# A change to a kernel

A Trainium2 kernel in raw Bass. Each change is traced through the code before it is run; then its result is given, and at the end why.

## The inputs

From the reference program:

~~~python
kernel_name = 'mk_macaron_d1_jaxref_r8_966d9e'
~~~

The reference program's inputs, by name, type and shape:

~~~text
L0_attn_hidden_states: float32 [16, 256, 128]
L0_attn_Wq: float32 [128, 128]
L0_attn_Wk: float32 [128, 128]
L0_attn_Wv: float32 [128, 128]
L0_attn_Wb: float32 [128, 4]
L0_attn_conv_q_w: float32 [128, 4]
L0_attn_conv_k_w: float32 [128, 4]
L0_attn_conv_v_w: float32 [128, 4]
L0_attn_ms_w3: float32 [128, 3]
L0_attn_ms_w15: float32 [128, 15]
L0_attn_ms_w31: float32 [128, 31]
L0_attn_kernel_mix_w: float32 [96, 32]
L0_attn_channel_mixer_w: float32 [128, 128]
L0_attn_fusion_w1: float32 [140, 256]
L0_attn_fusion_b1: float32 [256]
L0_attn_fusion_w2: float32 [256, 12]
L0_attn_fusion_b2: float32 [12]
L0_attn_o_norm_w: float32 [32]
L0_attn_Wo: float32 [128, 128]
L0_ffn_gate_w: float32 [8, 128]
L0_ffn_wi_gate: float32 [8, 512, 128]
L0_ffn_wi_up: float32 [8, 512, 128]
L0_ffn_wo: float32 [8, 128, 512]
~~~

## The kernel

This version passes the check below. Parts that the changes do not touch are left out, as marked.

~~~python
from contextlib import ExitStack
import numpy as np
import concourse.bass as bass
from concourse import mybir
F32 = mybir.dt.float32
F32R = mybir.dt.float32r
BF16 = mybir.dt.bfloat16
U32 = mybir.dt.uint32
ALU = mybir.AluOpType
ACT = mybir.ActivationFunctionType
AX = mybir.AxisListType
P = 128
BATCH, SEQ, D = 16, 256, 128
H, DH = 4, 32
CHUNK = 32
NT = BATCH * SEQ // P
# ... lines 17 to 21 left out
E, TOPK, F = 8, 2, 512
# ... lines 23 to 34 left out
GRP = 8
# ... lines 36 to 43 left out
NGRP = NT // GRP
# ... lines 45 to 89 left out
class Memory:
    def __init__(self, nc, ctx):
        self.nc, self.ctx = nc, ctx
    def sb(self, name, shape, dt=F32):
        return self.ctx.enter_context(self.nc.sbuf_tensor(name, list(shape), dt))
    def ps(self, name, shape, dt=F32):
        return self.ctx.enter_context(self.nc.psum_tensor(name, list(shape), dt))
    def sem(self, name):
        return self.ctx.enter_context(self.nc.semaphore(name))
# ... lines 99 to 208 left out
            last = pool.tensor_tensor(k.lag_lo[:, at, :], self.full[:, at, :], k.lag_hi[:, at, :], ALU.subtract)
            if n + 3 < PASSES:
                yield
        last.then_inc(folded, 1)
        pool.wait_ge(folded, 8)
        yield
class Steps:
    def __init__(self, eng, sem, base=0):
        self.eng, self.sem, self.base, self.n = eng, sem, base, 0
    def done(self, ins):
        self.n += 1
        ins.then_inc(self.sem, 1)
        self.eng.wait_ge(self.sem, self.base + self.n)
def scatter(pool, k, io, j, sent):
    pool.indirect_dma_start(io.queue, bass.IndirectOffsetOnAxis(ap=k.slot[:, j, 1:2], axis=0),
                            k.xn[:, j, :], None, bounds_check=SLOTS - 1, oob_is_err=False).then_inc(sent, 16)
def line_up(pool, k, io, j):
    pool.indirect_dma_start(io.line, bass.IndirectOffsetOnAxis(ap=k.slot[:, j, 0:1], axis=0),
                            k.wide[:, j, :], None, bounds_check=SLOTS - 1, oob_is_err=False).then_inc(k.lined, 16)
def gather(pool, table, index, dst, got):
    pool.indirect_dma_start(dst, None, table, bass.IndirectOffsetOnAxis(ap=index, axis=0)).then_inc(got, 16)
def table_rows(table, g):
    return table[1 + g * GRP * P:1 + (g + 1) * GRP * P, :].rearrange("(n p) d -> p n d", p=P)
def pick_rows(pool, table, k, q, dst, begin, end, got):
    for s in range(begin, end):
        gather(pool, table, k.inv[:, q * CT + s:q * CT + s + 1], dst[:, s, :], got[s] if q % E == 0 else got)
def find_spots(dve, link, place, base, lane):
    link(dve.tensor_scalar(base, place, -(P - 1) / 2.0, ROUND, ALU.add, ALU.add))
    link(dve.tensor_scalar(base, base, -ROUND, None, ALU.add))
    link(dve.tensor_tensor(lane, place, base, ALU.subtract))
def mark_spots(dve, link, k, g, base, lane, by_lane, by_base, spots, marked):
    dve.tensor_tensor(by_lane, bc(k.spots[:, S_LANE:S_LANE + P].unsqueeze(1), [P, GRP, P]),
                      bc(lane.unsqueeze(2), [P, GRP, P]), ALU.is_equal)
    link(dve.tensor_tensor(by_base, bc(k.spots[:, S_BASE:S_BASE + NL].unsqueeze(1), [P, GRP, NL]),
                           bc(base.unsqueeze(2), [P, GRP, NL]), ALU.is_equal))
    dve.tensor_scalar(spots[:, :, 0, :], by_base, k.spots[:, S_ROW:S_ROW + 1], None, ALU.mult)
    dve.tensor_tensor(spots[:, :, 1, :], by_base,
                      bc(k.spots[:, S_TILE + g * GRP:S_TILE + (g + 1) * GRP].unsqueeze(2), [P, GRP, NL]),
                      ALU.mult).then_inc(marked, 1)
def add_up(pool, io, token, src, stored):
    pool.indirect_dma_start(io.out, bass.IndirectOffsetOnAxis(ap=token, axis=0), src, None,
                            bounds_check=NTOK + SPARE - 1, oob_is_err=True, compute_op=ALU.add).then_inc(stored, 16)
def replace(pool, io, token, src, stored):
    pool.indirect_dma_start(io.out, bass.IndirectOffsetOnAxis(ap=token, axis=0), src, None,
                            bounds_check=NTOK + SPARE - 1, oob_is_err=True).then_inc(stored, 16)
def deliver(pool, io, token, src, stored):
    pool.indirect_dma_start(io.token, bass.IndirectOffsetOnAxis(ap=token, axis=0), src, None,
                            bounds_check=NTOK - 1, oob_is_err=False).then_inc(stored, 16)
def route(nc, io, keep, raw):
    k = keep
    with ExitStack() as ctx:
        m = Memory(nc, ctx)
        sem = lambda s: m.sem("r1_" + s)
        sb = lambda s, shape, dt=F32: m.sb("r1_" + s, shape, dt)
        stat, mv = sb("stat", [P, GRP, 6]), sb("mv", [P, GRP, 2])
        std, rstd, offset = sb("std", [P, NT]), sb("rstd", [P, NT]), sb("offset", [P, NT])
        level, spread = sb("level", [P, NT]), sb("spread", [P, NT])
        xT = sb("xT", [P, GRP * P])
        logit = sb("logit", [P, GRP, E])
        top, index = sb("top", [P, NT, 8]), [sb(f"index{i}", [P, GRP, 8], U32) for i in range(2)]
        hot = sb("hot", [P, GRP, TOPK, E], BF16)
        seen = [sb(f"seen{i}", [P, 1, TOPK * E], BF16) for i in range(2)]
        more = sb("more", [P, TOPK * E])
        prod, pos = sb("prod", [P, GRP * TOPK, E]), sb("pos", [P, GRP, TOPK])
        place, valid = sb("place", [P, NT, TOPK]), sb("valid", [P, NT, TOPK])
        warm = sb("warm", [P, 2 * P], BF16)
        gap, ratio, share = sb("gap", [P, NT]), sb("ratio", [P, NT]), sb("share", [P, NT, TOPK])
        base, lane, found = sb("base", [P, GRP]), sb("lane", [P, GRP]), sb("found", [P, NL])
        by_lane, by_base = sb("by_lane", [P, GRP, P], BF16), sb("by_base", [P, GRP, NL], BF16)
        spots = sb("spots", [P, GRP, 2, NL], BF16)
        tri = sb("tri", [P, 2 * P])
        ptr = m.ps("r1_ptr", [P, 2, 512])
        pidle = m.ps("r1_pidle", [P, 512])
        plog = [m.ps(f"r1_plog{i}", [P, 512]) for i in range(2)]
        ppos, plist, pbase = (m.ps("r1_" + n, [P, 512]) for n in ("ppos", "plist", "pbase"))
        chain = sem("chain")
        xgot, cleared, cgot, wiped = [sem(f"xgot{i}") for i in range(NGRP)], sem("cleared"), sem("cgot"), sem("wiped")
        sgot, later = sem("sgot"), sem("later")
        summed, centred = sem("summed"), sem("centred")
        varied, rooted, factored, normed = sem("varied"), sem("rooted"), sem("factored"), sem("normed")
# ... lines 289 to 295 stand in the diff
        block = ctx.enter_context(nc.Block(no_gpsimd_drain=True))
        @block.sync
        def _(sp):
            x = io.x.rearrange("(n p) d -> p n d", p=P)
            def keep_rows(g):
                sp.wait_ge(normed, g + 1)
                sp.dma_start(table_rows(io.table, g), k.xn[:, own(g), :]).then_inc(k.tabled, 16)
            sp.dma_start(k.x[:, own(0), :], x[:, own(0), :]).then_inc(xgot[0], 16)
            sp.dma_start(k.const[:], io.const).then_inc(cgot, 16)
            sp.dma_start(k.gate[:], io.gate).then_inc(cgot, 16)
            sp.dma_start(tri[:], io.tri).then_inc(cgot, 16)
            for g in range(1, NGRP):
                sp.dma_start(k.x[:, own(g), :], x[:, own(g), :]).then_inc(xgot[g], 16)
            sp.wait_ge(wiped, 4)
            clear(sp, io.queue, CLEARS, raw.blank, cleared)
            sp.dma_start(k.spots[:], io.spots).then_inc(sgot, 16)
            load_expert(sp, io, k.w, 0, later)
            for dst, src in raw.mix_loads(io):
                sp.dma_start(dst, src).then_inc(mgot, 16)
            loads = raw.loads(io, k)
            for dst, src in loads:
                sp.dma_start(dst, src).then_inc(later, 16)
            sp.dma_start(io.rows[SLOTS:SLOTS + 1, :], raw.blank[0:1, 0:D]).then_inc(later, 16)
            sp.dma_start(io.table[0:1, :], raw.blank[0:1, 0:ROW]).then_inc(k.tabled, 16)
            keep_rows(0)
            keep_rows(1)
            keep_rows(2)
            keep_rows(3)
            sp.wait_ge(later, 16 * (len(loads) + 2))
        @block.vector
        def _(dve):
            steps = Steps(dve, chain)
            link = steps.done
            def first_statistics():
                dve.wait_ge(xgot[0], 16)
                for j in range(GRP):
                    last = dve.bn_stats(stat[:, j, :], k.x[:, j, :])
                link(last)
                for j in range(GRP):
                    last = dve.bn_aggr(mv[:, j, :], stat[:, j, :])
                last.then_inc(varied, 1)
            def centre():
                dve.wait_ge(summed, 1)
                dve.scalar_tensor_tensor(k.gate[:], plist[:, 0:E], -1.0 / D, k.gate[:], ALU.mult, ALU.add).then_inc(centred, 1)
            def factor(g):
                dve.wait_ge(rooted, g + 1)
                link(dve.reciprocal(rstd[:, own(g)], std[:, own(g)]))
                if g:
                    dve.tensor_tensor(offset[:, own(g)], level[:, own(g)], rstd[:, own(g)], ALU.mult).then_inc(factored, 1)
                else:
                    dve.scalar_tensor_tensor(offset[:, own(g)], mv[:, :, 0], -1.0, rstd[:, own(g)],
# ... lines 347 to 352 stand in the diff
                link(last)
                for j in range(GRP):
                    last = dve.max_index(index[g % 2][:, j, :], top[:, g * GRP + j, :], logit[:, j, :])
                last.then_inc(ranked, 1)
            def one_hot(g):
                dve.wait_ge(ranked, g + 1)
                link(dve.tensor_tensor(
                    hot[:], bc(k.const[:, C_IOTA:C_IOTA + E].unsqueeze(1).unsqueeze(1), [P, GRP, TOPK, E]),
                    bc(index[g % 2][:, :, 0:TOPK].unsqueeze(3), [P, GRP, TOPK, E]), ALU.is_equal))
                dve.sem_inc(counted, 1)
            def tally(g):
                link(dve.tensor_reduce(more[:], hot[:].rearrange("p a b c -> p (b c) a"), AX.X, ALU.add))
                link(dve.tensor_tensor(k.count[:], k.count[:], more[:], ALU.add))
                dve.tensor_copy(seen[(g + 1) % 2][:, 0, :], k.count[:])
            def assign(g):
                dve.wait_ge(placed, g + 1)
                link(dve.tensor_tensor(prod[:], ppos[:, 0:GRP * TOPK * E].rearrange("p (a b) -> p a b", b=E),
                                       hot[:].rearrange("p a b c -> p (a b) c"), ALU.mult))
                link(dve.tensor_reduce(pos[:].rearrange("p a b -> p (a b)"), prod[:], AX.X, ALU.add))
                dve.tensor_scalar(valid[:, own(g), :], pos[:], float(CAP), None, ALU.is_lt)
                link(dve.scalar_tensor_tensor(place[:, own(g), :], index[g % 2][:, :, 0:TOPK], float(CAP), pos[:],
                                              ALU.mult, ALU.add))
                link(dve.scalar_tensor_tensor(place[:, own(g), :], place[:, own(g), :], -float(SLOTS), valid[:, own(g), :],
                                              ALU.add, ALU.mult))
                dve.tensor_scalar(k.slot[:, own(g), :], place[:, own(g), :], float(SLOTS), None, ALU.add).then_inc(slotted, 1)
            def mark(g):
                if not g:
                    dve.wait_ge(sgot, 16)
                find_spots(dve, link, place[:, own(g), 0], base[:], lane[:])
                behind(dve, listed, g)
                mark_spots(dve, link, k, g, base[:], lane[:], by_lane[:], by_base[:], spots[:], marked)
            dve.memset(warm[:], 0.0).then_inc(warmed, 1)
            for i, eps in enumerate((LN_EPS, L2_EPS, RMS_EPS)):
                last = dve.memset(k.eps[:, i:i + 1], eps)
            last.then_inc(warmed, 1)
            dve.memset(seen[0][:], 0.0)
            dve.memset(k.slot[:], 0)
            dve.memset(k.xn[:, :, D + 1:ROW], 0.0)
            link(dve.memset(k.count[:], 0.0))
            first_statistics()
            centre()
            dve.wait_ge(cgot, 48)
            dve.tensor_copy(k.upper[:], tri[:, 0:P])
            dve.tensor_copy(k.ones[:], tri[:, P:2 * P])
            dve.tensor_copy(k.xn[:, :, D], k.const[:, C_TOKEN:C_TOKEN + NT])
            factor(0)
            rank(0)
            one_hot(0)
            tally(0)
            rank(1)
            assign(0)
            one_hot(1)
            tally(1)
            factor(1)
            mark(0)
            assign(1)
            rank(2)
            one_hot(2)
            tally(2)
            factor(2)
            mark(1)
            assign(2)
            rank(3)
            factor(3)
            one_hot(3)
            mark(2)
            link(dve.tensor_tensor(gap[:], top[:, :, 1], top[:, :, 0], ALU.subtract))
            dve.tensor_tensor(gap[:], gap[:], rstd[:], ALU.mult).then_inc(gapped, 1)
            assign(3)
            mark(3)
            dve.wait_ge(listed, NGRP)
            link(dve.tensor_copy(found[:], plist[:, 0:NL]))
            dve.tensor_tensor(k.inv[:], found[:], plist[:, NL:2 * NL], ALU.add).then_inc(indexed, 1)
            dve.wait_ge(based, 1)
            dve.tensor_copy(raw.base[:].rearrange("p a b -> p (a b)"), pbase[:, 0:3 * D])
            dve.wait_ge(powered, 1)
            link(dve.tensor_scalar(gap[:], ratio[:], 1.0, None, ALU.add))
            link(dve.reciprocal(share[:, :, 0], gap[:]))
            link(dve.tensor_tensor(share[:, :, 1], share[:, :, 0], ratio[:], ALU.mult))
            dve.scalar_tensor_tensor(k.share[:], share[:], 0.5, valid[:], ALU.mult, ALU.mult)
        @block.scalar
        def _(act):
            def root(g):
                if g:
                    act.wait_ge(squared, g)
                    act.activation(std[:, own(g)], spread[:, own(g)], ACT.Sqrt, bias=k.eps[:, 0:1],
                                   scale=1.0 / D).then_inc(rooted, 1)
                else:
# ... lines 441 to 449 stand in the diff
                                          accum_out=spread[:, j:j + 1])
                last.then_inc(squared, 1)
            def normalise(g):
                act.wait_ge(factored, g + 1)
                for j in range(g * GRP, (g + 1) * GRP):
                    last = act.activation(k.xn[:, j, 0:D], k.x[:, j, :], ACT.Identity, bias=offset[:, j:j + 1],
                                          scale=rstd[:, j:j + 1])
                last.then_inc(normed, 1)
            def keep(g):
                for n in range(2):
                    act.wait_ge(turned, g * 2 + n + 1)
                    act.activation(xT[:, n * 512:n * 512 + 512], ptr[:, n, :], ACT.Copy).then_inc(evac, 1)
            act.wait_ge(warmed, 2)
            act.activation(ratio[:, 0:3], k.eps[:], ACT.Sqrt)
# ... lines 464 to 480 stand in the diff
        @block.tensor
        def _(pe):
            def turn(g):
                pe.wait_ge(xgot[g], 16)
                for n in range(2):
                    behind(pe, evac, 2 * g + n - 1 if g else 0)
                    for j in range(4):
                        mm = pe.transpose(ptr[:, n, j * P:j * P + P], k.x[:, g * GRP + n * 4 + j, :],
                                          k.const[:, C_ID:C_ID + P])
                    mm.then_inc(turned, 1)
            def score(g):
                if not g:
# ... lines 493 to 507 stand in the diff
                pe.matmul(ppos[:, 0:GRP * TOPK * E], k.upper[:], flat, start=True, stop=False)
                for j in range(GRP - 1):
                    pe.matmul(ppos[:, (j + 1) * TOPK * E:GRP * TOPK * E], k.ones[:],
                              bc(flat[:, j:j + 1, :], [P, GRP - 1 - j, TOPK * E]), start=False, stop=False)
                pe.matmul(ppos[:, 0:GRP * TOPK * E], k.ones[:], bc(seen[g % 2][:], [P, GRP, TOPK * E]),
                          start=False, stop=True).then_inc(placed, 1)
            def list_spots(g):
                pe.wait_ge(marked, g + 1)
                for j in range(GRP):
                    at = g * GRP + j
                    mm = pe.matmul(plist[:, 0:2 * NL], by_lane[:, j, :], spots[:, j, :, :].rearrange("p t a -> p (t a)"),
                                   start=(at == 0), stop=(at == NT - 1))
                mm.then_inc(listed, 1)
            pe.wait_ge(warmed, 1)
            for _ in range(24):
                pe.matmul(pidle[:, 0:2 * P], warm[:, 0:P], warm[:], start=True, stop=True)
            pe.wait_ge(cgot, 48)
            pe.matmul(plist[:, 0:E], tri[:, P:2 * P], k.gate[:], start=True, stop=True).then_inc(summed, 1)
            keep_clock(pe, k, pidle, 4)
            for g in range(2):
# ... lines 528 to 543 stand in the diff
            count(2)
            keep_clock(pe, k, pidle, 12)
            list_spots(2)
            count(3)
# ... lines 548 to 554 stand in the diff
        def _(pool):
            pool.memset(raw.blank[:], 0.0).then_inc(wiped, 1)
            pool.memset(raw.mixT[:], 0.0).then_inc(wiped, 1)
            pool.memset(raw.w1s[:], 0.0).then_inc(wiped, 1)
            pool.memset(raw.w1t[:], 0.0).then_inc(wiped, 1)
            pool.wait_ge(cleared, 16 * CLEARS)
            for j in range(EARLY):
                if j % GRP == 0:
                    pool.wait_ge(normed, j // GRP + 1)
                    pool.wait_ge(slotted, j // GRP + 1)
                scatter(pool, k, io, j, k.queued[0])
            pool.wait_ge(indexed, 1)
            pool.wait_ge(k.tabled, 16 * (NGRP + 1))
            pick_rows(pool, io.table, k, 0, first_rows(k, ROW), 0, OPEN_TILES, k.first)
        return range(chain.num, listed.num + 1)
def first_rows(k, width):
    return k.first_rows[:, 0:CT * width].rearrange("p (s d) -> p s d", d=width)
def keep_clock(pe, k, bank, count):
    ident = k.const[:, C_ID:C_ID + P].bitcast(BF16)
    for _ in range(count):
        pe.matmul(bank[:, 0:2 * P], ident[:, 0:P], ident, start=True, stop=True)
def clear_part(sp, table, n, blank, done):
    flat = table.rearrange("(p r) d -> p (r d)", p=P)
    step = blank.shape[1]
    end = min((n + 1) * step, flat.shape[1])
    sp.dma_start(flat[:, n * step:end], blank[:, 0:end - n * step]).then_inc(done, 16)
def clear(sp, table, parts, blank, done):
    flat = table.rearrange("(p r) d -> p (r d)", p=P)
    size = flat.shape[1] // parts
    for n in range(parts):
        sp.dma_start(flat[:, n * size:(n + 1) * size], blank[:, 0:size]).then_inc(done, 16)
def load_expert(sp, io, w, e, got):
    sp.dma_start(w[:].rearrange("p a b -> p (a b)"), io.wexp[bass.ds(e * P, P), :]).then_inc(got, 16)
def experts(nc, io, keep, name, raw=None, spent=None):
    k = keep
    with ExitStack() as ctx:
        m = Memory(nc, ctx)
        sem = lambda s: m.sem(f"{name}_{s}")
        sb = lambda s, shape, dt=F32: m.sb(f"{name}_{s}", shape, dt)
        w = [k.w, sb("expert1", [P, 3, F])]
        width = ROW if raw else WIDE
        xs = [first_rows(k, width)] + [sb(f"xs{i}", [P, CT, width])[:] for i in range(1, NX)]
        token = sb("token", [P, TOPK * E, CT], U32)
        factor = None if raw else sb("factor", [P, TOPK * E, CT])
        xhi, xlo = ([sb(f"x{n}{i}", [P, CAP], F32R) for i in range(2)] for n in ("hi", "lo"))
        whi, wlo = ([sb(f"w{n}{i}", [P, 2, F], F32R) for i in range(2)] for n in ("hi", "lo"))
        sg = [sb(f"sg{i}", [P, HALF]) for i in range(2)]
        hid = [sb(f"hid{i}", [P, FT, CAP]) for i in range(2)]
        NR = 4
        rows = [sb(f"rows{i}", [P, CT, D]) for i in range(NR)]
        pt, po = m.ps(f"{name}_pt", [P, 2, 512]), m.ps(f"{name}_po", [P, 2, 512])
        pg = [m.ps(f"{name}_pg{i}", [P, 512]) for i in range(2)]
        pu = [m.ps(f"{name}_pu{i}", [P, 512]) for i in range(2)]
        wgot, dgot = [sem(f"wgot{i}") for i in range(2)], [sem(f"dgot{i}") for i in range(2)]
        xgot = [sem(f"xgot{i}") for i in range(NX)]
        picked = k.picked
        turned, evac, gued, silued, hidden = sem("turned"), sem("evac"), sem("gued"), sem("silued"), sem("hidden")
        rounded, wsplit, xsplit = sem("rounded"), sem("wsplit"), sem("xsplit")
        if raw:
            folded, blanked, emptied = sem("folded"), sem("blanked"), sem("emptied")
        downed, rready, indexed = sem("downed"), sem("rready"), sem("indexed")
        stored = [[sem(f"stored{i}") for i in range(NR)], k.delivered] if raw else k.stored
        first = k.first if raw else [sem(f"opened{i}") for i in range(2)]
        FIRST_PART = OPEN_TILES * P
        queued = k.queued[0 if raw else 1]
        block = ctx.enter_context(nc.Block(no_gpsimd_drain=True))
        NQ = TOPK * E
        NB = 2 * FT
        DOWN_AT = (2, 3, 4, 5, 6)
        ROWS_AT = lambda q: (2, 4) if q else (6, 7)
        TURN_AT = lambda q: 1 if q else 5
        REST_AT = 1
        SPLIT_AT = (3, 5)
        EVAC_AT = (3, 4, 5, 6, 7)
        LAST = NQ - 1
        LINE_PARTS = 4
        LINED = E if raw else 1
        SENT_WITH = (0, 0, 0, 1, 3, 3, 3, 4)
        FETCHED_WITH = (3, 3, 3, 3, 3, 1, 0, 0)
        BY_TOKEN = (1,) if raw else (0, 1)
# ... lines 635 to 723 left out
        def _(pe):
            def turn(q, part):
                if q >= LINED:
                    pe.wait_ge(xgot[q % NX], rows_got(q))
                elif q:
                    pe.wait_ge(picked[q % NX], rows_got(q))
                behind(pe, xsplit, 2 * q - 1 + part if q else 0)
                for s in range(OPEN_TILES if part else 0, CT if part else OPEN_TILES):
                    if not q and (raw or s in (0, OPEN_TILES)):
                        pe.wait_ge(first[s if raw else part], 16)
                    at = s % OPEN_TILES * P
                    mm = pe.transpose(pt[:, part, at:at + P], rows_of(q)[:, s, 0:D], k.const[:, C_ID:C_ID + P])
                    if s == OPEN_TILES - 1 or s == CT - 1:
                        mm.then_inc(turned, 1)
                    if raw and not q and not part:
                        keep_clock(pe, k, pu[1], 3)
            def down(tile):
                q, s = divmod(tile, CT)
                par = q % 2
                if s == 0:
                    pe.wait_ge(hidden, NB * q + (NB if q < LAST else FT))
                    behind(pe, dgot[par], 16 * (q // 2))
                if q == LAST and s == 2:
                    pe.wait_ge(hidden, NB * q + NB)
                behind(pe, rready, tile - 1)
# ... lines 749 to 752 left out
            def gate_up(q, n):
                par = q % 2
                c, f = divmod(n, FT)
                behind(pe, hidden, NB * q + n - 1)
# ... lines 757 to 763 left out
            if not raw:
                keep_clock(pe, k, pu[1], 96)
            turn(0, 0)
            keep_clock(pe, k, pu[1], 4 if raw else 10)
            for q in range(NQ):
                pe.wait_ge(wsplit, 2 * q + 2)
                for n in range(NB):
# ... lines 771 to 773 left out
                    if not q and n == REST_AT:
                        turn(0, 1)
                    if n == TURN_AT(q) and q + 1 < NQ:
                        turn(q + 1, 0)
                        turn(q + 1, 1)
# ... lines 779 to 785 left out
        def _(act):
            def high_rows(q, part):
                act.wait_ge(turned, 2 * q + part + 1)
                cols = slice(FIRST_PART, CAP) if part else slice(0, FIRST_PART)
                act.activation(xhi[q % 2][:, cols], pt[:, part, 0:cols.stop - cols.start], ACT.Copy).then_inc(evac, 1)
            def high(q, i):
# ... lines 792 to 794 left out
                act.activation(whi[par][:, i, :], w[par][:, i, :], ACT.Copy).then_inc(rounded, 1)
# ... lines 796 to 926 left out
def behind(eng, sem, value):
    if value > 0:
        eng.wait_ge(sem, value)
def substitute(eng, link, nmat, inv, prod, first, last, left=0, right=CHUNK):
    for j in range(max(first, left), last):
        own = slice(left, min(j + 1, right))
# ... lines 933 to 938 left out
def attention(nc, io, keep, spent):
    k = keep
# ... lines 941 to 947 left out
    with ExitStack() as ctx:
        m = Memory(nc, ctx)
        sem = lambda s: m.sem("a_" + s)
# ... lines 951 to 1013 left out
        projected, bprojected, silued, tanhed, squared, sumsq, measured = (
            sem(n) for n in ("projected", "bprojected", "silued", "tanhed", "squared", "sumsq", "measured"))
# ... lines 1016 to 1029 left out
        rvaried, rrooted, rnormed, rturned, revac, scored, read_scores = (
            sem(n) for n in ("rvaried", "rrooted", "rnormed", "rturned", "revac", "scored", "read_scores"))
# ... lines 1032 to 1049 left out
        def _(sp):
# ... lines 1051 to 1067 left out
            for a in range(NGRP):
# ... lines 1069 to 1074 left out
                for half in range(HALVES):
                    behind(sp, zdone, 6 * a + 3 * half - 1)
# ... lines 1077 to 1087 left out
        def _(pool):
            def fetch(a, first=0, last=GRP):
                behind(pool, combined, a)
# ... lines 1091 to 1172 left out
        def _(pe):
            ident = k.const[:, C_ID:C_ID + P]
            def turn(a, halves=(0, 1)):
                for b in halves:
                    if a or b:
                        pe.wait_ge(normed, a + 1)
                    else:
                        pe.wait_ge(half_normed, 1)
                    behind(pe, zkept, 6 * (a - 1) + 3 - b if a else 0)
                    for j in range(4):
                        mm = pe.transpose(pz[:, b, j * P:j * P + P], k.xn[:, a * GRP + b * 4 + j, 0:D], ident)
                    mm.then_inc(turned, 1)
# ... lines 1185 to 1191 left out
            def keys(a, at, count):
                for i in range(at, min(at + count, KEYS)):
                    if i < 24:
                        b, step = divmod(i, 12)
                        if i == 6 and not a:
                            turn(0, (1,))
                        if i == 12 and not a:
                            keep_clock(pe, k, pp[:, 0, :], 3)
# ... lines 1200 to 1217 left out
                return min(at + count, KEYS)
            def values(a, at, count):
                for i in range(at, min(at + count, VALUES)):
# ... lines 1221 to 1227 left out
                return min(at + count, VALUES)
            def scales(q, at, count):
                a, half = divmod(q, 2)
                for i in range(at, min(at + count, SCALES)):
# ... lines 1232 to 1257 left out
                return min(at + count, SCALES)
            def lengths(a, b):
                pe.wait_ge(squared, 2 * a + b + 1)
                if not b:
                    behind(pe, mskept, 2 * a - 1)
# ... lines 1263 to 1269 left out
            def turn_values(g, half):
                if half:
                    pe.wait_ge(vkept, 2 * g + 1)
                else:
                    behind(pe, posread, g)
# ... lines 1275 to 1277 left out
            def gram(a, j):
                if not a:
                    pe.wait_ge(silued, 4)
                elif j == 0:
                    pe.wait_ge(silued, UNITS * a + 4)
                    behind(pe, ukept, 2 * a)
                    behind(pe, wkept, 2 * a)
# ... lines 1285 to 1295 left out
            def solve(g, half):
# ... lines 1297 to 1299 left out
                else:
# ... lines 1301 to 1303 left out
                    behind(pe, oscaled, 2 * g)
                    behind(pe, crossed, 2 * g)
# ... lines 1306 to 1335 left out
            def update(g, n):
                if n:
                    pe.wait_ge(subbed, 7 * g + n)
                else:
                    pe.wait_ge(ukept, 2 * g + 1)
                    behind(pe, okept, 2 * g)
                    behind(pe, crossed, 2 * g - 1)
# ... lines 1343 to 1369 left out
            def channels(q):
# ... lines 1371 to 1374 left out
                else:
                    behind(pe, okept, q - 1)
# ... lines 1377 to 1445 left out
            def route_score(r, first=0, last=GRP):
# ... lines 1447 to 1453 left out
                if last == GRP:
                    mm.then_inc(scored, 1)
# ... lines 1456 to 1466 left out
            def idle(g, count):
                if g == NGRP - 1:
                    keep_clock(pe, k, pz[:, 1, :], count)
            def stage(g):
# ... lines 1471 to 1518 left out
                filler = lambda count: scales(2 * a, part, count) if ahead else 0
# ... lines 1520 to 1548 left out
                if g + 2 < NGRP:
                    turn(g + 2)
# ... lines 1551 to 1566 left out
            keep_clock(pe, k, pp[:, 0, :], 56)
            turn(0, (0,))
            keep_clock(pe, k, pp[:, 0, :], 9)
# ... lines 1570 to 1580 left out
        def _(dve):
# ... lines 1582 to 1607 left out
            def normalise(a, mv, std, rstd, rooted, normed, first=0, end=GRP):
                dve.wait_ge(rooted, a + 1)
                if not first:
                    link(dve.reciprocal(rstd[:], std[:]))
                for j in range(first, end):
                    last = dve.tensor_scalar(k.xn[:, a * GRP + j, 0:D], tile(a, j), mv[:, j, 0:1], rstd[:, j:j + 1],
                                             ALU.subtract, ALU.mult)
                if end == GRP:
                    last.then_inc(normed, 1)
# ... lines 1617 to 1726 left out
            def means(q):
# ... lines 1728 to 1731 left out
                behind(dve, meanturned, q)
# ... lines 1733 to 1784 left out
            def pick(r):
                dve.wait_ge(scored, r + 1)
# ... lines 1787 to 1797 left out
            def one_hot(r):
# ... lines 1799 to 1803 left out
                if r + 1 < NGRP:
                    link(dve.tensor_reduce(more[:], hot[:].rearrange("p a b c -> p (b c) a"), AX.X, ALU.add))
                    link(dve.tensor_tensor(k.count[:], k.count[:], more[:], ALU.add))
                    link(dve.tensor_copy(seen[(r + 1) % 2][:, 0, :], k.count[:]))
# ... lines 1808 to 1847 left out
            def odd(g, n):
                a, r = g + 1, g - 1
                ahead, here, past, later = a < NGRP, g >= 0, r >= 0, g + 2 < NGRP
                if past and n == 0:
                    normalise(r, rmv, rstd1, rrstd, rrooted, rnormed)
# ... lines 1853 to 1887 left out
                if later and here and n == 5:
                    normalise(g + 2, mv, std, rstd, rooted, normed)
# ... lines 1890 to 1955 left out
            link(dve.memset(k.count[:], 0.0))
# ... lines 1957 to 1980 left out
        def _(act):
# ... lines 1982 to 1989 left out
            def normalise_rows(a):
                act.wait_ge(leveled, 1)
                for j in range(GRP):
                    last = act.activation(k.xn[:, a * GRP + j, 0:D], k.x[:, a * GRP + j, :], ACT.Identity,
                                          bias=offset[:, j:j + 1], scale=rstd[:, j:j + 1])
                last.then_inc(normed, 1)
            def high_rows(a, b):
                act.wait_ge(turned, 2 * a + b + 1)
                act.activation(xhi[a % 2][:, 2 * b:2 * b + 2, PAD:PAD + SEQ],
                               pz[:, b, :].rearrange("p (s l) -> p s l", s=2), ACT.Copy).then_inc(xhigh, 1)
            by_seq = lambda ap, b: ap[:, :, 2 * b:2 * b + 2, :].rearrange("p n s c -> p s n c")
            bank = lambda b: pz[:, b, :].rearrange("p (s n c) -> p s n c", s=2, n=NCH)
            def silu_keys(a, b):
                act.wait_ge(projected, UNITS * a + b + 1)
                if not b:
                    behind(act, kkept, a)
                act.activation(by_seq(kq[:, 1, :, :, :], b), bank(b), ACT.Silu).then_inc(silued, 1)
            def tanh_betas(a, b):
                act.wait_ge(bprojected, 2 * a + b + 1)
                raw = low[:].rearrange("p a b -> p (a b)").rearrange("p (n s c) -> p n s c", n=NCH, s=SEQS)
                act.activation(by_seq(raw, b), bank(b), ACT.Tanh, scale=0.5).then_inc(tanhed, 1)
# ... lines 2011 to 2017 left out
            def silu_queries(a, b):
# ... lines 2019 to 2022 left out
                behind(act, sumsq, 2 * a + b)
                act.activation(sq[:], part[:, :, 2 * b:2 * b + 2, :], ACT.Square).then_inc(squared, 1)
            def silu_values(a, unit):
                b = 1 - unit
                act.wait_ge(projected, UNITS * a + unit + 5)
                if not unit:
                    behind(act, vready, a)
                act.activation(by_seq(v32, b), bank(b), ACT.Silu).then_inc(silued, 1)
                act.wait_ge(silued, UNITS * a + unit + 5)
                act.activation(vhi[:, 2 * b:2 * b + 2, LAGS - 1:LAGS - 1 + SEQ].rearrange("p s (n c) -> p s n c", n=NCH),
                               by_seq(v32, b), ACT.Copy).then_inc(vhigh, 1)
            def keep_values(g, half):
                act.wait_ge(vturned, 2 * g + half + 1)
                if not half:
                    behind(act, mixed, 2 * g)
                act.activation(v[:, half * HCH:half * HCH + HCH, :].rearrange("p n d -> p (n d)"), pp[:, 0, :],
                               ACT.Copy).then_inc(vkept, 1)
# ... lines 2040 to 2043 left out
            def keep_u(g, half):
                act.wait_ge(solved, 2 * g + half + 1)
                for i, part in enumerate(halves_of(g, U_AT(g))):
                    n = half * HCH + i * (HCH // 2)
                    last = act.activation(u[:, n:n + HCH // 2, :, :].rearrange("p n s d -> p (n s) d"), part, ACT.Copy)
                last.then_inc(ukept, 1)
            def keep_part(q, kind, first, end, delay):
                head, at = slice(first * DH, end * DH), q % 2 * HCH
                raw = pz[head, 0 if kind == Z_NEAR else 1, :].rearrange("p (s n c) -> p n s c", s=SEQS, n=HCH)
                last = act.activation(z[kind][head, at:at + HCH, :, delay:], raw[:, :, :, 0:CHUNK - delay], ACT.Copy)
                if delay:
                    over = HCH - q % 2
                    last = act.activation(z[kind][head, at + 1:at + over + 1, :, 0:delay],
                                          raw[:, 0:over, :, CHUNK - delay:], ACT.Copy)
                return last
            def keep_apart(q):
                act.wait_ge(zdone, 3 * q + 1)
                behind(act, chaned, q)
# ... lines 2062 to 2064 left out
            def keep_stacked(q):
                act.wait_ge(zdone, 3 * q + 2)
                behind(act, chaned, q)
# ... lines 2068 to 2070 left out
            def keep_near(q):
                act.wait_ge(zdone, 3 * q + 3)
                behind(act, chaned, q)
                keep_part(q, Z_NEAR, ROWS - 1, ROWS, SPILL)
                keep_part(q, Z_NEAR, 0, ROWS - 1, 0).then_inc(zkept, 1)
            def keep_scales(q):
                act.wait_ge(chaned, q + 1)
                behind(act, mixed, q - 2)
                act.activation(ms[q % 3][:].rearrange("p n d -> p (n d)"), pp[:, 1, :], ACT.Copy).then_inc(mskept, 1)
            def keep_means(q):
                act.wait_ge(meanturned, q + 1)
                behind(act, hidden, 2 * q)
                act.activation(meanT[:].rearrange("p n s c -> p (n s c)"), pp[0:STACK, 1, :], ACT.Copy,
                               scale=1.0 / DH).then_inc(meankept, 1)
            def gelu(q, f):
                act.wait_ge(hidden, 2 * q + f + 1)
                behind(act, gated, q)
                behind(act, scored, q // 2)
# ... lines 2089 to 2098 left out
            def root_mix(q):
                act.wait_ge(summed, q + 1)
                act.activation(ors[:], oss[:], ACT.Sqrt, bias=k.eps[:, 2:3], scale=1.0 / DH).then_inc(orooted, 1)
            def keep_mixture(q):
                act.wait_ge(oturned, q + 1)
                behind(act, done, q)
                act.activation(oT[:].rearrange("p s n c -> p n s c"),
                               mixback[q % 2].rearrange("p (n s c) -> p n s c", n=HCH, s=SEQS),
                               ACT.Copy).then_inc(okept, 1)
# ... lines 2108 to 2110 left out
            def route_keep(r, half):
                act.wait_ge(rturned, 2 * r + half + 1)
                bank = pz[:, 0, :] if r == NGRP - 1 and not half else pp[:, 0, :]
                act.activation(x2T[:, half * 512:half * 512 + 512], bank, ACT.Copy).then_inc(revac, 1)
# ... lines 2115 to 2209 left out
            for j in range(OWN):
                rest = act.activation(k.xn[:, last * GRP + j, 0:D], k.x[:, last * GRP + j, :], ACT.Identity,
                                      bias=offset[:, j:j + 1], scale=rrstd[:, j:j + 1])
            rest.then_inc(rnormed, 1)
            route_power(last)
class Kept:
    def __init__(self, m):
# ... lines 2217 to 2228 left out
        self.count = m.sb("count", [P, TOPK * E])
# ... lines 2230 to 2245 left out
class Dram:
    def __init__(self, nc, arrays):
# ... lines 2248 to 2253 left out
        self.tri = given("tri")
# ... lines 2255 to 2266 left out
def program(nc, io):
    with ExitStack() as ctx:
        keep = Kept(Memory(nc, ctx))
        with ExitStack() as first:
            raw = Raw(Memory(nc, first))
            spent = route(nc, io, keep, raw)
            spent = experts(nc, io, keep, "e1", raw, spent)
        attention(nc, io, keep, spent)
        experts(nc, io, keep, "e2")
# ... lines 2276 to 2284 left out
def layouts(inputs):
# ... lines 2286 to 2289 left out
    out = {
        "x": at("hidden_states").reshape(BATCH * SEQ, D),
        "const": shape_constants(), "tri": count_constants(), "spots": spot_constants(),
# ... lines 2293 to 2314 left out
~~~

## The check

Each version is built for the chip and then run in the instruction-level simulator with its race detector on. The run must end, and the outputs must be finite and agree with the reference within bounds. A version can fail by a data race, a semaphore race, a deadlock, NaN or inf, wrong values, a read of memory that it has not written, or a refusal by the build. The simulator fills memory that was never written with NaN and refuses most reads of bytes that still belong to an earlier tile.

## Change 1, to the kernel above

~~~diff
--- before.py
+++ after.py
@@ -289,7 +289,7 @@
         turned, evac, scored, gapped, powered = (sem(n) for n in ("turned", "evac", "scored", "gapped", "powered"))
         ranked, counted, placed, slotted = sem("ranked"), sem("counted"), sem("placed"), sem("slotted")
         mgot, based, warmed, indexed = sem("mgot"), sem("based"), sem("warmed"), sem("indexed")
-        totalled, levelled, squared = sem("totalled"), sem("levelled"), sem("squared")
+        levelled, squared = sem("levelled"), sem("squared")
         marked, listed = sem("marked"), sem("listed")
         def own(g):
             return slice(g * GRP, (g + 1) * GRP)
@@ -347,6 +347,9 @@
                                              ALU.mult, ALU.mult).then_inc(factored, 1)
             def rank(g):
                 dve.wait_ge(scored, g + 1)
+                if g:
+                    dve.tensor_scalar(level[:, own(g)], plog[g % 2][:, GRP * E:GRP * E + GRP], -1.0 / D, None,
+                                      ALU.mult).then_inc(levelled, 1)
                 link(dve.tensor_copy(logit[:].rearrange("p a b -> p (a b)"), plog[g % 2][:, 0:GRP * E]))
                 for j in range(GRP):
                     last = dve.max(top[:, g * GRP + j, :], logit[:, j, :])
@@ -441,9 +444,6 @@
                     act.wait_ge(varied, 1)
                     act.activation(std[:, own(g)], mv[:, :, 1], ACT.Sqrt, bias=k.eps[:, 0:1]).then_inc(rooted, 1)
             def squares(g):
-                act.wait_ge(totalled, g)
-                act.activation(level[:, own(g)], pbase[:, 3 * D:3 * D + GRP], ACT.Copy,
-                               scale=-1.0 / D).then_inc(levelled, 1)
                 act.wait_ge(levelled, g)
                 for j in range(g * GRP, (g + 1) * GRP):
                     last = act.activation(k.xn[:, j, 0:D], k.x[:, j, :], ACT.Square, bias=level[:, j:j + 1],
@@ -464,17 +464,17 @@
             keep(0)
             root(0)
             keep(1)
+            keep(2)
             normalise(0)
             squares(1)
             root(1)
-            keep(2)
-            normalise(1)
+            keep(3)
             squares(2)
             root(2)
-            keep(3)
-            normalise(2)
+            normalise(1)
             squares(3)
             root(3)
+            normalise(2)
             normalise(3)
             act.wait_ge(gapped, 1)
             act.activation(ratio[:], gap[:], ACT.Exp).then_inc(powered, 1)
@@ -493,15 +493,13 @@
                     pe.wait_ge(centred, 1)
                 pe.wait_ge(evac, 2 * g + 2)
                 behind(pe, ranked, g - 1)
+                if g:
+                    for j in range(GRP):
+                        pe.matmul(plog[g % 2][:, GRP * E + j:GRP * E + j + 1], xT[:, j * P:j * P + P], tri[:, P:P + 1],
+                                  start=True, stop=True)
                 for j in range(GRP):
                     mm = pe.matmul(plog[g % 2][:, j * E:j * E + E], xT[:, j * P:j * P + P], k.gate[:], start=True, stop=True)
                 mm.then_inc(scored, 1)
-                if g:
-                    behind(pe, levelled, g - 1)
-                    for j in range(GRP):
-                        mm = pe.matmul(pbase[:, 3 * D + j:3 * D + j + 1], xT[:, j * P:j * P + P], tri[:, P:P + 1],
-                                       start=True, stop=True)
-                    mm.then_inc(totalled, 1)
             def count(g):
                 pe.wait_ge(counted, g + 1)
                 flat = hot[:].rearrange("p a b c -> p a (b c)")
@@ -528,16 +526,14 @@
                 turn(g)
                 keep_clock(pe, k, pidle, 4)
                 score(g)
-            keep_clock(pe, k, pidle, 6)
+            turn(2)
             count(0)
-            turn(2)
+            score(2)
             keep_clock(pe, k, pidle, 4)
-            score(2)
+            count(1)
             turn(3)
             keep_clock(pe, k, pidle, 6)
-            count(1)
             list_spots(0)
-            keep_clock(pe, k, pidle, 6)
             score(3)
             keep_clock(pe, k, pidle, 6)
             list_spots(1)
@@ -548,7 +544,6 @@
             keep_clock(pe, k, pidle, 10)
             list_spots(3)
             pe.wait_ge(mgot, 16 * H)
-            pe.wait_ge(levelled, NGRP - 1)
             raw.mix(pe, k, pbase).then_inc(based, 1)
             keep_clock(pe, k, pidle, 18)
         @block.gpsimd
~~~

### Trace

1. The hunks in order.
 - Semaphores: `totalled` goes; `levelled` and `squared` stay.
 - `rank(g)`, g > 0: a new DVE `tensor_scalar` reads `plog[g % 2][:, 64:72]`, writes `level[:, own(g)]` and increments `levelled`.
 - `squares(g)`: the ACT copy out of `pbase` and its `totalled` wait go.
 - Scalar order: `keep(2)`, `keep(3)`, `squares(2)` and `squares(3)` come earlier relative to the `normalise` calls.
 - `score(g)`, g > 0: eight one-column matmuls go to `plog` columns 64 to 71 before the logit matmuls; the `pbase` ones go, with `behind(pe, levelled, g - 1)`.
 - PE order: `turn(2)`, `count(0)`, `score(2)`, `count(1)`, `turn(3)`, with fewer idle matmuls.
 - The PE wait `levelled >= NGRP - 1` before `raw.mix` goes.

2. Sizes and names. NT = 4096/128 = 32, GRP = 8, NGRP = 4 and GRP * E = 64. Columns 64 to 71 fit the 512-column fp32 bank. `totalled` had its users in `score` and `squares`, both removed. The returned range still runs from `chain.num` to `listed.num`, so one fewer number inside it is harmless.

3. Do the new matmuls lose data to `start=True`? There are eight of one column, then eight of eight columns, each with `start=True` and none accumulating. The Trainium skill's PSUM page says that flag clears the written bits over the bank, not the data. Columns 64 to 71 keep their sums while columns 0 to 63 are written. The stationary operand is `xT`, and the moving one is `tri[:, P:P + 1]`, which PE can read after `cgot >= 48`. The result is a per-token sum, as before.

4. Is the new DVE read ordered after the write? `scored` sits on the last logit matmul, and matmuls complete in program order by the TensorE page. `rank(g)` waits `scored >= g + 1`, so all sixteen results are there. An fp32 PSUM source with an SBUF destination is legal for DVE. The value is sum * (-1/D), the same as the former ACT copy's scale.

5. Can PE overwrite `plog` while `level` is being read? `score(3)` writes `plog[1]`, last read by `rank(1)`, and waits `ranked >= 2`. That increment is on `rank(1)`'s last `max_index`, behind the `tensor_scalar` on the FIFO DVE, with the linked `tensor_copy` wait between them. `score(2)` needs `ranked >= 1` and writes `plog[0]`; a concurrent `rank(1)` reads `plog[1]`, another bank. No conflict appears.

6. Readers of `level`. `squares(g)` still has `act.wait_ge(levelled, g)`. `rank(0)` adds nothing; `rank(1)`, `rank(2)`, `rank(3)` bring 1, 2, 3, all from DVE. `factor(g)` reads `level` on DVE without a direct link. Does that leave a same-engine read after write open? `factor(g)` waits `rooted >= g + 1`; `root(g)` waits `squared >= g`, and `squares(g)` waited `levelled >= g`. The chain passes through ACT and covers the write. DVE also reaches `rank(2)` only after `factor(1)`, so `levelled` 2 cannot arrive before `squares(1)` has waited for 1.

7. `xT` is one buffer, and `keep(2)` now precedes `normalise(0)`. Could it overwrite data that `score(1)` reads? It waits `turned >= 5`, incremented by `turn(2)`, which follows all sixteen matmuls of `score(1)` in PE order. `keep(3)` waits 7, which comes from `turn(3)` after `score(2)`. `turn(2)` itself waits `evac` 3 and 4, which are `keep(1)`'s two reads of `ptr`; `turn(3)` waits 5 and 6. Both sides close.

8. `xn` scratch. `squares(2)` now runs before `normalise(1)` but writes only group 2's rows. `normalise(2)` rewrites them after `factored >= 3`, which follows `rooted` 3 and `squared` 2. `normed` still rises in order 0, 1, 2, 3, so `keep_rows(g)` and the pool scatters see final rows. `std` and `spread` use disjoint columns for each group.

9. `ppos`, `hot` and `seen` under the new PE order. `count(1)` waits `counted >= 2`. `one_hot(1)` gives it after `assign(0)` has read `ppos` with a linked instruction. `one_hot(1)` overwrites `hot` only after `assign(0)` waited `placed >= 1`, so `count(0)` has finished reading. `tally(1)` rewrites `seen[0]` after that same wait, and `tally(2)` rewrites `seen[1]` after `assign(1)` waited `placed >= 2`.

10. Deadlock, first part. PE runs `turn(0)`, `score(0)`, `turn(1)`, `score(1)` with ACT's `keep(0)`, `root(0)`, `keep(1)`. `turn(2)` needs `evac` 4, so `keep(2)` runs. `count(0)` needs `one_hot(0)`, which follows `factor(0)` and `rank(0)`; `rooted` 1 comes from `root(0)`. `score(2)` needs `evac` 6 and `ranked` 1, both available. DVE's `rank(1)` gives `levelled` 1, and `assign(0)` has `placed` 1. `count(1)` then has `counted` 2. `normalise(0)`, `squares(1)` and `root(1)` feed `factor(1)`.

11. Deadlock, later part. `turn(3)` needs `evac` 6. `list_spots(0)` needs `mark(0)`, behind `factor(1)` only. ACT's `keep(3)` needs `turned` 8, issued before `list_spots(0)`. `score(3)` needs `evac` 8 and `ranked` 2. DVE goes `assign(1)` (`placed` 2), `rank(2)`, `factor(2)` after ACT's `squares(2)` and `root(2)`, then `mark(1)` with `listed` 1. `list_spots(1)` and `count(2)` follow, `assign(2)` passes, and `rank(3)` has `scored` 4. ACT's `normalise(1)` has `factored` 2; `squares(3)` gets `levelled` 3 and `root(3)` frees `factor(3)`. `mark(2)` needs `listed` 2; `list_spots(2)`, `count(3)`, `assign(3)`, `mark(3)` and `list_spots(3)` follow in turn. `normalise(2)`, `normalise(3)` and the `gapped` wait also pass. There is no cycle.

12. The removed PE wait before `raw.mix`. It protected ACT's read of `pbase` columns 384 to 391. Both that read and the matmuls writing those columns are gone. The remaining printed reader takes columns 0 to 383 after `based`. The body of `raw.mix` is left out, but its argument is unchanged.

13. Weighing. Every moved buffer keeps an ordering chain and the level values are unchanged. The riskiest new access is DVE's read of the sum columns in `plog`, closed before by `dve.wait_ge(scored, g + 1)` and after by `behind(pe, ranked, g - 1)`. The forecast is a pass.

Verdict before the run: it passes the check (chance of passing: 91 in 100).

### Result

The version passed the check. It also gave the right result on a Trainium2 chip.

## Why change 1 passed

A near version failed with a data race:

~~~text
PsumBankConflict: PSUM bank conflict (core 0): Activation READ(r1_plog1) and the earlier DVE READ(r1_plog1) both use PSUM bank 4, partitions 0-31, and nothing orders them: the earlier instruction is DVE instruction #52 and engine Activation is only synchronized with DVE instructions through #30.
Prior Instruction I-169 : DVE TensorCopy wait:S[r1_scored]>=2 out=[dt.float32@r1_logit_set:[[64, 128], [1, 64]]] in=[dt.float32@r1_plog1_set:[[512, 128], [1, 64]]]  update:S[r1_chain]++1
[cut]
~~~

From that version to this one:

~~~diff
--- before.py
+++ after.py
@@ -348,4 +348,7 @@
             def rank(g):
                 dve.wait_ge(scored, g + 1)
+                if g:
+                    dve.tensor_scalar(level[:, own(g)], plog[g % 2][:, GRP * E:GRP * E + GRP], -1.0 / D, None,
+                                      ALU.mult).then_inc(levelled, 1)
                 link(dve.tensor_copy(logit[:].rearrange("p a b -> p (a b)"), plog[g % 2][:, 0:GRP * E]))
                 for j in range(GRP):
@@ -442,7 +445,4 @@
                     act.activation(std[:, own(g)], mv[:, :, 1], ACT.Sqrt, bias=k.eps[:, 0:1]).then_inc(rooted, 1)
             def squares(g):
-                act.wait_ge(scored, g + 1)
-                act.activation(level[:, own(g)], plog[g % 2][:, GRP * E:GRP * E + GRP], ACT.Copy,
-                               scale=-1.0 / D).then_inc(levelled, 1)
                 act.wait_ge(levelled, g)
                 for j in range(g * GRP, (g + 1) * GRP):
@@ -494,6 +494,4 @@
                 pe.wait_ge(evac, 2 * g + 2)
                 behind(pe, ranked, g - 1)
-                if g > 2:
-                    pe.wait_ge(levelled, g - 2)
                 if g:
                     for j in range(GRP):
~~~

The easiest place to break was the new home of the row sums: they share `plog[g % 2]`, one PSUM bank, with the logits. The logits are read by DVE's `tensor_copy`. In the near version ACT read columns 64 to 71 of that bank after `act.wait_ge(scored, g + 1)`, while DVE read columns 0 to 63 after the same `scored` level. Both waits order a reader after PE and neither orders the readers against each other.

The message names this pair: Activation READ and DVE READ of `r1_plog1`, bank 4, with the TensorCopy waiting on `r1_scored` >= 2. It says Activation was synchronized with DVE only through #30, while the copy was #52. The deciding rule is in the message and in the Trainium skill's PSUM page: two engines must not access one bank and quadrant together, two reads at disjoint columns included.

Here `dve.tensor_scalar(level[:, own(g)], plog[g % 2][:, GRP * E:GRP * E + GRP], ...)` puts both reads on DVE's queue. ACT gets `level` from SBUF after `act.wait_ge(levelled, g)`. PE's reuse of the bank is held by `behind(pe, ranked, g - 1)`, an increment later on the same DVE queue. In the kernel before the change the sums stood in `pbase`, apart from the logits' bank.

The trace in hindsight. The forecast was right. Steps 4 and 5 decided it: DVE reads the sums after `scored`, and PE reuses the bank only after `ranked`. Neither they nor step 13 asks whether ACT and DVE could read one `plog` bank together, which is what the near version's run exposes; the reason for moving the read to DVE is thus only implied. Step 11 is false in "`list_spots(0)` needs `mark(0)`, behind `factor(1)` only": `mark(0)` also has `dve.wait_ge(sgot, 16)`, fed by the sync queue's load of `k.spots`, which does not wait on PE's later work, so no cycle follows. The pass agrees with the deadlock and `xT` reuse analysis. Step 12 leaves the body of `raw.mix` unseen, and the pass settles that doubt for this check.

To carry over. When a matmul result is moved into a PSUM bank that already has a reader, list every engine that reads the bank and check for an order between the readers too, even at disjoint columns; a shared wait on PE's semaphore gives none.
